# A change to a kernel

A Trainium2 kernel in raw Bass. Each change is traced through the code before it is run; then its result is given, and at the end why.

## The inputs

The reference program's inputs, by name, type and shape:

~~~text
x: float32 [16, 256, 256]
ctx_1024: float32 [16, 256, 256]
mask_BxS2_if1: int32 [16, 256]
L0_attn_w_qkv: float32 [768, 256]
L0_attn_w_proj: float32 [256, 256]
L0_attn_q_norm_w: float32 [16]
L0_attn_k_norm_w: float32 [16]
L0_xattn_Wq: float32 [256, 256]
L0_xattn_Wk: float32 [256, 256]
L0_xattn_Wv: float32 [256, 256]
L0_xattn_Wo: float32 [256, 256]
L0_ffn_routing_token: float32 [256]
L0_ffn_gamma_l: float32 [256]
L0_ffn_w1_l: float32 [128, 256]
L0_ffn_b1_l: float32 [128]
L0_ffn_w2_l: float32 [256, 128]
L0_ffn_b2_l: float32 [256]
L0_ffn_gamma_h: float32 [256]
L0_ffn_w1_h: float32 [1024, 256]
L0_ffn_b1_h: float32 [1024]
L0_ffn_w2_h: float32 [256, 1024]
L0_ffn_b2_h: float32 [256]
~~~

## The kernel

This version passes the check below. Parts that the changes do not touch are left out, as marked.

~~~python
from contextlib import ExitStack
import numpy as np
import concourse.bass as bass
from concourse import mybir
B, T, D, H = 16, 256, 256, 16
HD = D // H
P = 128
TT = T // P
C = D // P
HC = P // HD
TERMS_Q = (0, 0, 0, 1, 1, 2)
TERMS_K = (0, 1, 2, 0, 1, 0)
NPROD = len(TERMS_Q) * HD
ROW_BIAS = NPROD
ROW_MAX = NPROD + 1
K_MAX = ROW_MAX
K_ALL = ROW_MAX + 3
VW = 32
HG = 4
NG = H // HG
NB = T // VW
PG = NG // C
FCH = 9
LIGHT = FCH - 1
BIG = -1e30
NORM_EPS, LN_EPS = 1e-6, 1e-5
def build(nc, io):
    f32, bf16, i32 = mybir.dt.float32, mybir.dt.bfloat16, mybir.dt.int32
    f32r = mybir.dt.float32r
    ALU, ACT, AX = mybir.AluOpType, mybir.ActivationFunctionType, mybir.AxisListType
    ctx = ExitStack()
    with ctx:
        def sb(name, shape, dt=f32):
            return ctx.enter_context(nc.sbuf_tensor(name, shape, dt))
        def sem(name):
            return ctx.enter_context(nc.semaphore(name))
# ... lines 37 to 95 left out
        kb = nc.dram_tensor("kb", [B, T], bf16)
        bank = [ctx.enter_context(nc.psum_tensor(f"bank{i}", [P, 512], f32)) for i in range(8)]
        bankb = [bk[:, :].bitcast(bf16) for bk in bank]
        OT_BANK, FFN_BANK = 3, 4
        QK1_BANK, V_BANK = (4, 7), (None, 5, 7)
        X1T_BANK, XNT_BANK = 6, 7
        MAX_BANK = (None, 3, 7)
        TOK_BANK, DIM_BANK = (5, 7), 5
        PROJ_BANK = (None, 6, 7)
        SPLIT_BANK = (None, (5, 6), (6, 5))
        HIDDEN_BANK = (4, 3)
        def two(name):
            return [None, sem(name + "1"), sem(name + "2")]
# ... lines 109 to 135 left out
        def wait(eng, s, value):
            if isinstance(value, int) and value <= 0:
                return
            eng.wait_ge(s, value)
        def wait_apart(eng, *waits):
            for s, value in waits:
                wait(eng, s, value)
        def tokens(dram, b):
            return dram[bass.ds(b, 1)].rearrange("o (t p) d -> p (o t) d", p=P)
        def dims(dram, b):
            return dram[bass.ds(b, 1)].rearrange("o (c p) t -> p (o c) t", p=P)
        def first(b):
            return isinstance(b, int) and b == 0
        def starting(b):
            return b == 0
        def live(b):
            return not isinstance(b, int) or 0 <= b < B
        def iterations(step):
            for i in range(-2, B + 4):
                step(i)
        turns = [turn for i in range(B + 1) for turn in (("S", 1, i), ("S", 2, i - 1), ("T", 1, i), ("T", 2, i - 1))
                 if 0 <= turn[2] < B]
        RING = (0, 1, 2)
        def ring_bank(kind, a, b, h):
            return bank[RING[(H * turns.index((kind, a, b)) + h) % len(RING)]]
        def wait_ring(eng, kind, a, b, h):
            tile = H * turns.index((kind, a, b)) + h - len(RING)
            if tile >= 0:
                before, a0, b0 = turns[tile // H]
                eng.wait_ge((s_mx if before == "S" else s_exp)[a0], H * b0 + tile % H + 1)
        def stack_of(a, b):
            if a == 1 and b == 0:
                return stk[2]
            if a == 2 and b == B - 1:
                return [stk1q2 if b % 2 else stk[1][0], stk[1][1]]
            if a == 1 and b % 2 == 0:
                return [stk1q2, stk[1][1]]
            return stk[a]
        def values_of(a, b):
            return va1[b % 2] if a == 1 else va2
# ... lines 176 to 202 left out
        def _(sp):
            def load(dst, src, s):
                sp.dma_start(dst, src).then_inc(s, 16)
# ... lines 206 to 214 left out
            def stack_parts(a, b, nth, s):
                terms = (TERMS_Q, TERMS_K)[s]
                for part, ready in ((0, s_hi[a]), (1, s_mid[a]), (2, s_split[a])):
                    sp.wait_ge(ready, 2 * b + nth + 1)
                    for r in range(len(terms)):
                        if terms[r] == part:
                            load(stack_of(a, b)[s][r * HD:(r + 1) * HD, :, :], nat[a][s][:, part, :], s_stk[a])
            def stacks(a, b):
# ... lines 223 to 235 left out
                for nth, s in enumerate((None, (0, 1), (1, 0))[a]):
                    if a == 1 and s == 1 and b > 1:
                        sp.wait_ge(s_st[1], H * b)
                    if not (a == 1 and first(b) and s == 1):
                        stack_parts(a, b, nth, s)
            def maxima(a, b):
                sp.wait_ge(s_mT[a], b + 1)
                load(stack_of(a, b)[0][ROW_MAX:ROW_MAX + 3, :, :], mT[a][:, :], s_ml[a])
            def step(i):
# ... lines 245 to 252 left out
                if live(c):
                    maxima(2, c)
                if live(i - 4):
                    sp.wait_ge(s_x[3], TT * (i - 3))
# ... lines 257 to 268 left out
        def _(pe):
            def mm(out, lhsT, rhs, start, stop, check=False):
                return nc.tensor.matmul(out, lhsT, rhs, start=start, stop=stop, skip_group_check=check)
            def tok_proj(out, src, t, w, lo, n):
                for c in range(C):
                    last = mm(out, src[:, c, t * P:(t + 1) * P], w[:, c, lo:lo + n], c == 0, c == C - 1)
                return last
            def halves_proj(out, src, t, w, low_weights=0):
                products = [(x, y, c) for x, y in ((src[0], w[0]), (src[1], w[0]), (src[0], w[1])) for c in range(C)]
                for n, (x, y, c) in enumerate(products):
                    if n == 2 * C and low_weights:
                        pe.wait_ge(s_whalf, low_weights)
                    last = mm(out, x[:, c, t * P:(t + 1) * P], y[:, c, :], n == 0, n == len(products) - 1)
                return last
            def dim_proj(out, w, lo, src):
                for c in range(C):
                    last = mm(out, w[:, c, lo:lo + P], src[:, c, :], c == 0, c == C - 1)
                return last
            def four_transposes(k, src):
                for c in range(C):
                    for t in range(TT):
                        last = nc.tensor.transpose(bank[k][:, c * T + t * P:c * T + (t + 1) * P],
                                                   src[:, t, c * P:(c + 1) * P], idf[:, :])
                return last
            def qk1(b, t):
                pe.wait_ge(s_xlow, b + 1)
                wait(pe, s_qn, TT * b)
                if t == 0 and live(b - 5):
                    pe.wait_ge(s_y[3], b - 4)
                if t == 1 and live(b - 4):
                    pe.wait_ge(s_xnT, b - 3)
                elif t == 1 and live(b - 3):
                    pe.wait_ge(s_mT[2], b - 2)
                halves_proj(bank[QK1_BANK[t]][:, :], xTp, t, wqk1, 2 if first(b) else 0).then_inc(s_qk1, 1)
            def v1(b):
                if first(b):
                    pe.wait_ge(s_whalf, 4)
                if live(b - 2):
                    pe.wait_ge(s_rest[2], 2 * (b - 2) + 1)
                elif live(b - 1):
                    pe.wait_ge(s_rest[1], 2 * (b - 1) + 1)
                for t in range(TT):
                    last = halves_proj(bank[V_BANK[1]][:, t * D:(t + 1) * D], xTp, t, wv1)
                last.then_inc(s_v[1], 1)
            def transpose_x1(b):
                pe.wait_ge(s_x[1], TT * (b + 1))
                four_transposes(X1T_BANK, xo[1]).then_inc(s_x1t, 1)
# ... lines 316 to 329 left out
            def v2(b):
                if live(b - 1):
                    pe.wait_ge(s_y[2], b)
                elif live(b + 2):
                    pe.wait_ge(s_qn, TT * (b + 3))
                for t in range(TT):
                    last = halves_proj(bank[V_BANK[2]][:, t * D:(t + 1) * D], ctxp, t, wv2)
                last.then_inc(s_v[2], 1)
            def q2(b):
                pe.wait_ge(s_x1T, b + 1)
                for c in range(C):
                    last = dim_proj(bank[SPLIT_BANK[2][0]][:, c * T:(c + 1) * T], wq2, c * P, x1T)
                last.then_inc(s_nat[2], 1)
            def transpose_xn(b):
                pe.wait_ge(s_xn, TT * (b + 1))
                if live(b + 1):
                    pe.wait_ge(s_mT[2], b + 2)
                four_transposes(XNT_BANK, xn).then_inc(s_xnt, 1)
            def hidden(b, j):
                if j == 0:
# ... lines 350 to 352 left out
                    if live(b + 4):
                        pe.wait_ge(s_qn, TT * (b + 4) + 1)
                    else:
                        wait(pe, s_y[3], b)
                elif j == 1:
                    if live(b + 1):
                        pe.wait_ge(s_oT[2], NG * (b + 2))
                    else:
                        wait(pe, s_g, FCH * b)
                else:
                    pe.wait_ge(s_g, FCH * b + j - 1)
                out = bank[HIDDEN_BANK[j % 2]][:, 0:T]
                products = [(w, x, c) for w, x in ((w1h, xnh), (w1h, xnl), (w1l, xnh)) for c in range(C)]
# ... lines 366 to 368 left out
            def transpose_qk1(b):
                pe.wait_ge(s_rope, TT * (b + 1))
                if live(b - 3):
                    pe.wait_ge(s_onT[2], b - 2)
                pe.wait_ge(s_va[1], b + 1)
                four_transposes(SPLIT_BANK[1][0], qr[:, :, 0:D]).then_inc(s_nat[1], 1)
                if live(b - 2):
                    pe.wait_ge(s_rest[2], 2 * (b - 1))
                wait(pe, s_rest[1], 2 * b)
                four_transposes(SPLIT_BANK[1][1], qr[:, :, D:2 * D]).then_inc(s_nat[1], 1)
            def scores(a, b, h):
                if h == 0:
                    if a == 1 and b <= 1:
                        pe.wait_ge(s_rows, 3 * (b + 1))
                    elif a == 1 and b == 2:
                        pe.wait_ge(s_rows, 7)
                    pe.wait_ge(s_stk[a], 16 * NSTK[a] * (b + 1))
# ... lines 386 to 389 left out
                if on_pe:
                    blocks = out[:, 0:3 * P].rearrange("p (k t) -> p k t", k=3)
                    mm(blocks[:, 0:3:2, :], idb[:, :], cmaskb[:, :, :], True, False, True)
                mm(out[:, 0:P], q[0:K_MAX, h, 0:P], kk[0:K_MAX, h, 0:P], not on_pe, not on_pe, True)
                mm(out[:, P:3 * P], q[0:K_MAX, h, P:T], kk[0:K_MAX, h, :], not on_pe, True, True)\
                    .then_inc(s_s[a], 1)
            def transpose_max(a, b):
                pe.wait_ge(s_mp[a], b + 1)
                if a == 2:
                    pe.wait_ge(s_va[2], b + 1)
                else:
                    if live(b - 3):
                        pe.wait_ge(s_g, FCH * (b - 3) + LIGHT)
                    if live(b - 2):
                        pe.wait_ge(s_oT[2], NG * (b - 1))
# ... lines 405 to 408 left out
            def scores_t(a, b, h):
                if h == 0:
                    pe.wait_ge(s_ml[a], 16 * (b + 1))
                wait_ring(pe, "T", a, b, h)
                out = ring_bank("T", a, b, h)
                q, kk = stack_of(a, b)
                mm(out[:, 0:T], kk[0:K_ALL, h, 0:P], q[0:K_ALL, h, :], True, True)
                mm(out[:, T:3 * P], kk[0:K_ALL, h, P:T], q[0:K_ALL, h, P:T], True, True).then_inc(s_st[a], 1)
            def values(a, b, gr):
                pe.wait_ge(s_prob[a], H * b + HG * (gr + 1))
                if gr == 0:
# ... lines 420 to 424 left out
                    elif live(b - 2):
                        pe.wait_ge(s_g, FCH * (b - 1))
                else:
                    pe.wait_ge(s_oT[a], NG * b + gr)
                v = values_of(a, b)
                for key in range(2):
                    for j in range(HG):
                        h = HG * gr + j
                        out = bank[OT_BANK][VW * j:VW * (j + 1), :]
                        if key == 0:
                            mm(out[:, 0:T], v[:, 0, h, :], pr[:, h % (2 * HG), 0:T], True, False, True)
                        else:
                            last = mm(out[:, P:T], v[:, 1, h, :], pr[:, h % (2 * HG), T:3 * P], False, True, True)
                last.then_inc(s_pv[a], 1)
            def out_tokens(b):
                pe.wait_ge(s_oT[2], NG * (b + 1))
                for t in range(TT):
                    if t == 0:
                        if live(b + 3):
                            pe.wait_ge(s_va[1], b + 4)
                        elif live(b + 1):
                            pe.wait_ge(s_rest[2], 2 * (b + 1) + 1)
                        else:
                            wait(pe, s_onT[2], b)
                    else:
                        if live(b + 3):
                            pe.wait_ge(s_qn, TT * (b + 4))
                        else:
                            wait(pe, s_xnT, b)
                    for gr in range(NG):
# ... lines 455 to 457 left out
            def out_dims(b):
                pe.wait_ge(s_on[2], TT * (b + 1))
                four_transposes(DIM_BANK, on[2]).then_inc(s_ont, 1)
            def out_proj(a, b):
                if first(b):
                    pe.wait_ge(s_wcross, 16 * N_CROSS)
                if a == 1:
                    if live(b + 1):
                        pe.wait_ge(s_rest[1], 2 * (b + 2))
                    else:
                        pe.wait_ge(s_rest[2], 2 * b)
                    pe.wait_ge(s_onT[1], C * (b + 1))
                else:
                    pe.wait_ge(s_onT[2], b + 1)
                for t in range(TT):
                    last = tok_proj(bank[PROJ_BANK[a]][:, t * D:(t + 1) * D], onT[a], t, (None, wo1, wo2)[a], 0, D)
                last.then_inc(s_o[a], 1)
            def ffn_out(b, t, j):
                if t == 0 and j == 0:
                    pe.wait_ge(s_g, FCH * (b + 1))
                last = mm(bank[FFN_BANK][:, t * D:(t + 1) * D], g[:, j, t * P:(t + 1) * P], w2[:, j, :],
                          j == 0, j == FCH - 1)
                if t == TT - 1 and j == FCH - 1:
                    last.then_inc(s_o[3], 1)
            def phase(heads, others):
                for h in range(H + 1):
                    for other in others.get(h, []):
                        other()
                    if heads and h < H:
                        heads(h)
            def step(i):
                s, c, f, l = i, i - 1, i - 2, i - 3
                others = {}
                def add(at, fn, *args):
                    others.setdefault(at, []).append(lambda: fn(*args))
                if live(c):
                    add(X1T_AT, transpose_x1, c)
# ... lines 495 to 499 left out
                    add(OUT2_AT[1], out_tokens, f)
                    add(OUT2_AT[2], out_dims, f)
                    add(OUT2_AT[3], out_proj, 2, f)
                if live(l):
                    for j in range(FCH):
                        add(HIDDEN_AT[j], hidden, l, j)
                phase((lambda h: scores(1, s, h)) if live(s) else None, others)
                others = {}
                if first(i + 1):
                    add(0, qk1, i + 2, 0)
                    add(0, qk1, i + 2, 1)
                if live(i + 1):
                    add(QKT_AT, transpose_qk1, i + 1)
                if live(s):
                    add(MAX1_AT, transpose_max, 1, s)
                if live(c):
                    add(V2_AT, v2, c)
                if live(l):
                    for j in range(FCH):
                        add(FFN0_AT[j], ffn_out, l, 0, j)
                phase((lambda h: scores(2, c, h)) if live(c) else None, others)
                others = {}
                if live(c):
                    add(MAX2_AT, transpose_max, 2, c)
                if live(f):
                    add(XNT_AT, transpose_xn, f)
                if live(l):
                    for j in range(FCH):
                        add(FFN1_AT[j], ffn_out, l, 1, j)
                if live(s):
                    for gr in range(NG - 1):
                        add(HG * gr + VALUES_AFTER, values, 1, s, gr)
                phase((lambda h: scores_t(1, s, h)) if live(s) else None, others)
                others = {}
                if live(s):
                    add(K2_AT, k2, s)
                    add(OUT1_AT[0], values, 1, s, NG - 1)
                if live(i + 2) and not first(i + 1):
                    add(QK1_AT[0], qk1, i + 2, 0)
                if live(i + 2) and not first(i + 1):
                    add(QK1_AT[1], qk1, i + 2, 1)
                if live(s):
                    add(OUT1_AT[1], out_proj, 1, s)
                if live(i + 2):
                    add(V1_AT, v1, i + 2)
                if live(c):
                    for gr in range(NG - 1):
                        add(HG * gr + VALUES_AFTER, values, 2, c, gr)
                phase((lambda h: scores_t(2, c, h)) if live(c) else None, others)
            pe.wait_ge(s_whalf, 1)
            pe.wait_ge(s_const, 1)
            iterations(step)
        @block.scalar
        def _(act):
            def copy(out, in_):
                return nc.scalar.activation(out, in_, ACT.Copy)
            def copy_v(a, b):
                act.wait_ge(s_v[a], b + 1)
                wait(act, s_pv[a], NG * (b - 1) if a == 1 else NG * b)
                copy(values_of(a, b)[:, :, :, 0:HD], bank[V_BANK[a]][:, :].rearrange("p (t h d) -> p t h d", t=TT, h=H))\
                    .then_inc(s_va[a], 1)
            def copy_dims(dst, k):
                return copy(dst[:, :, :], bank[k][:, :].rearrange("p (c t) -> p c t", c=C))
            def copy_out(b):
                act.wait_ge(s_ont, b + 1)
                wait(act, s_o[2], b)
                copy_dims(onT[2], DIM_BANK).then_inc(s_onT[2], 1)
            def copy_group(a, b, gr):
                act.wait_ge(s_pv[a], NG * b + gr + 1)
                if a == 1:
                    wait(act, s_tok, C * b)
                    wait(act, s_ott, TT * (b - 1))
                elif live(b + 1):
                    act.wait_ge(s_tok, C * (b + 1) + gr // PG + 1)
                else:
                    wait(act, s_ott, TT * b)
                copy(oT[:, gr, :], bank[OT_BANK][:, 0:T]).then_inc(s_oT[a], 1)
            def copy_x1(b):
                act.wait_ge(s_x1t, b + 1)
                wait(act, s_nat[2], 2 * b)
                copy_dims(x1T, X1T_BANK).then_inc(s_x1T, 1)
            def copy_xn(b):
                act.wait_ge(s_xnt, b + 1)
                wait(act, s_h, FCH * b)
                copy_dims(xnh, XNT_BANK).then_inc(s_xnhigh, 1)
            def high_ctx(b):
                act.wait_ge(s_ctxT, 16 * (b + 1))
                wait(act, s_v[2], b)
                copy(ctxp[0][:, :, :], ctxT[:, :, :]).then_inc(s_chigh, 1)
            def high_x(b):
                act.wait_ge(s_xT, 16 * (b + 1))
                wait(act, s_v[1], b)
                copy(xTp[0][:, :, :], xT[:, :, :]).then_inc(s_xhigh, 1)
            def exponential(a, b, h):
                act.wait_ge(s_st[a], H * b + h + 1)
                if h >= 2 * HG:
                    act.wait_ge(s_pv[a], NG * b + h // HG - 1)
                elif a == 1:
                    wait(act, s_pv[2], NG * (b - 1) - 2 + h // HG + 1)
                    wait(act, s_pv[1], NG * b)
                elif live(b + 1):
                    act.wait_ge(s_pv[1], NG * (b + 1) + 3 + h // HG)
                else:
                    act.wait_ge(s_pv[2], NG * (b - 1) + 3 + h // HG)
                nc.scalar.activation(pr[:, h % (2 * HG), :], ring_bank("T", a, b, h)[:, 0:3 * P], ACT.Exp, scale=HD ** -0.5)\
                    .then_inc(s_exp[a], 1)
            def gelu(b, j):
                act.wait_ge(s_h, FCH * b + j + 1)
                if j == 0:
                    if first(b):
                        act.wait_ge(s_wffn, 16 * N_FFN)
                        act.wait_ge(s_w1, 1)
                    wait(act, s_o[3], b)
                nc.scalar.activation(g[:, j, :], bank[HIDDEN_BANK[j % 2]][:, 0:T], ACT.Gelu, bias=b1[:, j:j + 1])\
                    .then_inc(s_g, 1)
            def load_ffn():
                load(w1raw[:, :, 0:LIGHT * P], io["w1h"].rearrange(chunks, p=P), s_wffn)
                load(w1raw[:, :, LIGHT * P:FCH * P], io["w1l"].rearrange(chunks, p=P), s_wffn)
                load(w2[:, 0:LIGHT, :], io["w2h"].rearrange(chunks, p=P), s_wffn)
                load(w2[:, LIGHT, :], io["w2l"], s_wffn)
                load(b1[:, 0:LIGHT], io["b1h"], s_wffn)
                load(b1[:, LIGHT:FCH], io["b1l"], s_wffn)
                load(gam[:, :, :], io["gam"], s_wffn)
                load(b2[:, :, :], io["b2"].rearrange("(o s) d -> o s d", o=1).to_broadcast([P, 2, D]), s_wffn)
            def step(i):
# ... lines 625 to 631 left out
                if live(c):
                    high_part(2, c, 0, 1)
                for j in range(FCH):
                    if j == COPY2_AT and live(f):
                        copy_out(f)
                    if j == MIDQ_AT and live(c):
                        mid_part(2, c, 0, 1)
                    if live(l):
                        gelu(l, j)
                wait(act, s_warm, i + 2)
                nc.scalar.activation(warm[:, :], minus_half[:, 0:1], ACT.Exp).then_inc(s_warm, 1)
                if first(i + 1):
                    high_x(i + 2)
                if live(i + 1):
                    high_part(1, i + 1, 0, 0)
                    high_part(1, i + 1, 1, 1)
                if first(i + 1):
                    stack_keys(i + 1, 0)
                    squares(i + 2, 0)
                    squares(i + 2, 1)
                    stack_keys(i + 1, 1)
                    stack_keys(i + 1, 2)
                if live(c):
                    copy_v(2, c)
                if live(i + 2) and not first(i + 1):
                    high_x(i + 2)
                if live(s):
                    high_ctx(s)
                for h in range(H):
                    if live(s):
                        if h % HG == 0 and h >= 2 * HG:
                            copy_group(1, s, h // HG - 2)
                        exponential(1, s, h)
                    if h == COPY_XN_AT and live(f):
                        copy_xn(f)
                for h in range(H):
                    if live(s):
                        if h == COPY1_AT[0]:
                            copy_group(1, s, NG - 2)
                        if h == COPY1_AT[1]:
                            high_part(2, s, 1, 0)
                        if h == COPY1_AT[2]:
                            copy_group(1, s, NG - 1)
                    for t in range(TT):
                        if h == SQ_AT[t] and live(i + 2) and not first(i + 1):
                            squares(i + 2, t)
                    if live(c):
                        if h % HG == 0 and h >= 2 * HG:
                            copy_group(2, c, h // HG - 2)
                        exponential(2, c, h)
                    if h == COPY_V1_AT and live(i + 2):
                        copy_v(1, i + 2)
                if first(i + 1):
                    act.wait_ge(s_stk[1], 16 * NSTK[1])
                    load_ffn()
            def squares(b, t):
                act.wait_ge(s_qk1, TT * b + t + 1)
                wait(act, s_ss, TT * b)
                wait(act, s_rope, TT * b)
                nc.scalar.activation(sq[:, t, :], bank[QK1_BANK[t]][:, :], ACT.Square).then_inc(s_sq, 1)
            def high_part(a, b, s, nth):
                act.wait_ge(s_nat[a], 2 * b + nth + 1)
                wait(act, s_stk[a], 16 * NSTK[a] * b)
                copy(nat[a][s][:, 0, :], bank[SPLIT_BANK[a][s]][:, :]).then_inc(s_hi[a], 1)
            def mid_part(a, b, s, nth):
                act.wait_ge(s_rest[a], 2 * b + nth + 1)
                copy(nat[a][s][:, 1, :], rest[:, :]).then_inc(s_mid[a], 1)
            def load(dst, src, s):
                act.dma_start(dst, src).then_inc(s, 16)
            def stack_keys(b, part):
                act.wait_ge((s_hi, s_mid, s_split)[part][1], 2 * b + 2)
                for r in range(len(TERMS_K)):
                    if TERMS_K[r] == part:
                        load(stack_of(1, b)[1][r * HD:(r + 1) * HD, :, :], nat[1][1][:, part, :], s_stk[1])
# ... lines 706 to 711 left out
        def _(dve):
            V = nc.vector
            def take_rest(a, b, s, nth):
                dve.wait_ge(s_hi[a], 2 * b + nth + 1)
                n = nat[a][s]
                if nth == 1:
                    dve.wait_ge(s_split[a], 2 * b + 1)
                elif a == 1:
                    wait(dve, s_split[2], 2 * (b - 1))
                elif live(b + 1):
                    dve.wait_ge(s_split[1], 2 * (b + 2))
                else:
                    dve.wait_ge(s_split[2], 2 * b)
                V.tensor_tensor(rest[:, :], bank[SPLIT_BANK[a][s]][:, :], n[:, 0, :], ALU.subtract)\
                    .then_inc(s_rest[a], 1)
            def split_rest(a, b, s, nth):
                n = nat[a][s]
                dve.wait_ge(s_rest[a], 2 * b + nth + 1)
                V.tensor_copy(n[:, 1, :], rest[:, :]).then_inc(s_mid[a], 1)
                low_part(a, b, s, nth)
            def low_part(a, b, s, nth):
                n = nat[a][s]
                dve.wait_ge(s_mid[a], 2 * b + nth + 1)
                V.tensor_tensor(n[:, 2, :], rest[:, :], n[:, 1, :], ALU.subtract).then_inc(s_split[a], 1)
            def split(a, b, s, nth):
                take_rest(a, b, s, nth)
                split_rest(a, b, s, nth)
            cm = cmask[:, :, :].rearrange("p k t -> p (k t)")
            def maxima(a, b, between):
                for h in range(H):
                    if h in between:
                        between[h]()
                    scored = ring_bank("S", a, b, h)
                    dve.wait_ge(s_s[a], H * b + h + 1)
                    if a in MASKED_ON_PE:
                        V.tensor_reduce(mx3[:, h, :], scored[:, 0:3 * P].rearrange("p (k t) -> p k t", k=3),
                                        AX.X, ALU.max, negate=True).then_inc(s_mx[a], 1)
                        continue
                    for t, lo, hi in ((0, 0, P), (1, P, 3 * P)):
                        masked = scored[:, lo:hi]
                        last = V.tensor_tensor_reduce(out=masked, in0=masked, in1=cm[:, 2 * P - (hi - lo):2 * P],
                                                      scale=1.0, scalar=-3e38, op0=ALU.add, op1=ALU.max,
                                                      accum_out=mx2[:, t, h:h + 1])
                    last.then_inc(s_mx[a], 1)
            def max_parts(a, b):
                dve.wait_ge(s_mx[a], H * (b + 1))
                if a in MASKED_ON_PE:
                    V.tensor_copy(nm[a][:, 0, :], mx3[:, :, 0])
                    V.tensor_tensor(nm[a][:, 1, :], mx3[:, :, 1], mx3[:, :, 2], ALU.min).then_inc(s_nm[a], 1)
                else:
                    V.tensor_scalar(nm[a][:, :, :], mx2[:, :, :], -1.0, None, ALU.mult).then_inc(s_nm[a], 1)
                dve.wait_ge(s_nm[a], 4 * b + 1)
                wait(dve, s_mt[a], b)
                V.tensor_copy(mp[a][:, :, 0, :], nm[a][:, :, :]).then_inc(s_nm[a], 1)
                dve.wait_ge(s_nm[a], 4 * b + 2)
                V.tensor_tensor(nr[a][:, :, :], nm[a][:, :, :], mp[a][:, :, 0, :], ALU.subtract).then_inc(s_nm[a], 1)
                dve.wait_ge(s_nm[a], 4 * b + 3)
                V.tensor_copy(mp[a][:, :, 1, :], nr[a][:, :, :]).then_inc(s_nm[a], 1)
                dve.wait_ge(s_nm[a], 4 * b + 4)
                V.tensor_tensor(mp[a][:, :, 2, :], nr[a][:, :, :], mp[a][:, :, 1, :], ALU.subtract).then_inc(s_mp[a], 1)
            def max_t(a, b):
                dve.wait_ge(s_mt[a], b + 1)
                wait(dve, s_ml[a], 16 * b)
                V.tensor_copy(mT[a][:, :], bankb[MAX_BANK[a]][0:3 * H, 0:T]).then_inc(s_mT[a], 1)
            def divide_pair(b, pair):
                n = C * b + pair + 1
                groups = slice(PG * pair, PG * (pair + 1))
                dve.wait_ge(s_oT[1], NG * b + PG * (pair + 1))
                wait(dve, s_on[1], n - C)
                wait(dve, s_onT[1], n - C)
                V.transpose(tok[:, groups, :].rearrange("p g t -> p (g t)"),
                            oT[:, groups, :].rearrange("p g t -> p (g t)")).then_inc(s_tok, 1)
                dve.wait_ge(s_tok, n)
                o = tok[:, groups, :].rearrange("p g (k w) -> p g k w", w=VW)
                V.reciprocal(rden[1][:, groups, :], o[:, :, :, HD]).then_inc(s_rd[1], 1)
                dve.wait_ge(s_rd[1], n)
                V.tensor_tensor(on[1][:, pair, :].rearrange("p (k g d) -> p g k d", g=PG, d=HD), o[:, :, :, 0:HD],
                                rden[1][:, groups, :].rearrange("p g (k o) -> p g k o", o=1)
                                .to_broadcast([P, PG, NB, HD]), ALU.mult).then_inc(s_on[1], 1)
                dve.wait_ge(s_on[1], n)
                wait(dve, s_o[1], b)
                V.transpose(onT[1][:, pair, :], on[1][:, pair, :]).then_inc(s_onT[1], 1)
            def normalise_cross_heads(b):
                for t in range(TT):
                    dve.wait_ge(s_ott, TT * b + t + 1)
                    o = bank[TOK_BANK[t]][:, :].rearrange("p (h w) -> p h w", w=VW)
                    V.reciprocal(rden[2][:, t, :], o[:, :, HD]).then_inc(s_rd[2], 1)
                    dve.wait_ge(s_rd[2], TT * b + t + 1)
                    wait(dve, s_ont, b)
                    V.tensor_tensor(on[2][:, t, :].rearrange("p (h d) -> p h d", d=HD), o[:, :, 0:HD],
                                    rden[2][:, t, :].rearrange("p (h o) -> p h o", o=1).to_broadcast([P, H, HD]),
                                    ALU.mult).then_inc(s_on[2], 1)
            def add_residual(a, b, k, resid):
                dve.wait_ge(s_o[a], b + 1)
                wait(dve, s_x[a], TT * b)
                V.tensor_tensor(y[a][:, :, :], bank[k][:, :].rearrange("p (t d) -> p t d", t=TT), resid[:, :, :], ALU.add)\
                    .then_inc(s_y[a], 1)
            def statistics(a, b):
                dve.wait_ge(s_y[a], b + 1)
                for t in range(TT):
                    V.bn_stats(st[a][:, t, :], y[a][:, t, :]).then_inc(s_bn[a], 1)
                wait(dve, s_rs[a], b)
                if a == 2:
                    wait(dve, s_p2, b)
                for t in range(TT):
                    dve.wait_ge(s_bn[a], TT * b + t + 1)
                    V.bn_aggr(mv[a][:, t, :], st[a][:, t, :]).then_inc(s_mv[a], 1)
            def layer_norm(a, b):
                dve.wait_ge(s_rs[a], b + 1)
                if a == 1:
                    wait(dve, s_x1t, b)
                    wait(dve, s_x1c, b)
                elif a == 2:
                    wait(dve, s_x2b, b)
                else:
                    wait(dve, s_out, 16 * b)
                for t in range(TT):
                    V.tensor_scalar(xo[a][:, t, :], y[a][:, t, :], mv[a][:, t, 0:1], rstd[a][:, t:t + 1],
                                    ALU.subtract, ALU.mult).then_inc(s_x[a], 1)
            def scale2(b):
                dve.wait_ge(s_sc2, b + 1)
                wait(dve, s_xnt, b)
                dve.wait_ge(s_x[2], TT * (b + 1))
                for t in range(TT):
                    V.tensor_scalar(xn[:, t, :], xo[2][:, t, :], rr2[:, t:t + 1], None, ALU.mult).then_inc(s_xn, 1)
            def sum_squares(b, t):
                dve.wait_ge(s_sq, TT * b + t + 1)
                V.tensor_reduce(ss[:, t, :], sq[:, t, :].rearrange("p (h d) -> p h d", d=HD), AX.X, ALU.add)\
                    .then_inc(s_ss, 1)
            def roots_qk(b):
                dve.wait_ge(s_ss, TT * (b + 1))
                n = NEWTON * b
                V.tensor_scalar(ms[:, :, :], ss[:, :, :], 1.0 / HD, NORM_EPS, ALU.mult, ALU.add).then_inc(s_new, 1)
                dve.wait_ge(s_new, n + 1)
                V.tensor_scalar(nt[:, :, :].bitcast(i32), ms[:, :, :].bitcast(i32), 1, None, ALU.logical_shift_right)\
                    .then_inc(s_new, 1)
                dve.wait_ge(s_new, n + 2)
                V.tensor_scalar(rr[:, :, :].bitcast(i32), nt[:, :, :].bitcast(i32), -1.0, float(0x5F3759DF),
                                ALU.mult, ALU.add).then_inc(s_new, 1)
            def newton(b, k):
                n = NEWTON * b + 3 * k
                dve.wait_ge(s_new, n + 3)
                V.tensor_tensor(nt[:, :, :], rr[:, :, :], rr[:, :, :], ALU.mult).then_inc(s_new, 1)
                dve.wait_ge(s_new, n + 4)
                V.scalar_tensor_tensor(out=nt[:, :, :], in0=ms[:, :, :], scalar=-0.5, in1=nt[:, :, :],
                                       op0=ALU.mult, op1=ALU.mult).then_inc(s_new, 1)
                dve.wait_ge(s_new, n + 5)
                V.scalar_tensor_tensor(out=rr[:, :, :], in0=nt[:, :, :], scalar=1.5, in1=rr[:, :, :],
                                       op0=ALU.add, op1=ALU.mult).then_inc(s_new, 1)
            def scale_qk(b, t):
                dve.wait_ge(s_new, NEWTON * (b + 1))
                wait(dve, s_rope, TT * b)
                V.tensor_tensor(qn[:, t, :].rearrange("p (h d) -> p h d", d=HD),
                                bank[QK1_BANK[t]][:, :].rearrange("p (h d) -> p h d", d=HD),
                                rr[:, t, :].rearrange("p (h o) -> p h o", o=1).to_broadcast([P, 2 * H, HD]),
                                ALU.mult).then_inc(s_qn, 1)
            def scale_w1():
                dve.wait_ge(s_wffn, 16 * N_FFN)
                for c in range(C):
                    for which, lo, hi in ((0, 0, LIGHT * P), (1, LIGHT * P, FCH * P)):
                        w = w1raw[:, c, lo:hi]
                        V.tensor_scalar(w, w, gam[:, which, c:c + 1], None, ALU.mult)\
                            .then_inc(s_scaled, 1)
                V.tensor_tensor(b2sum[:, :], b2[:, 0, :], b2[:, 1, :], ALU.add).then_inc(s_scaled, 1)
                dve.wait_ge(s_scaled, N_SCALED)
                V.tensor_copy(w1h[:, :, :], w1raw).then_inc(s_halved, 1)
                dve.wait_ge(s_halved, 1)
                V.tensor_tensor(w1l[:, :, :], w1raw, w1h[:, :, :].bitcast(f32), ALU.subtract).then_inc(s_w1, 1)
            def low_xn(b):
                dve.wait_ge(s_xnhigh, b + 1)
                wait(dve, s_h, FCH * b)
                V.tensor_tensor(xnl[:, :, :], bank[XNT_BANK][:, :].rearrange("p (c t) -> p c t", c=C),
                                xnh[:, :, :].bitcast(f32), ALU.subtract).then_inc(s_xnT, 1)
            def step(i):
                s, c, f, l = i, i - 1, i - 2, i - 3
                def scaled(t):
                    if live(i + 1) and not first(i):
                        scale_qk(i + 1, t)
                def normalise_cross():
                    if live(f):
                        normalise_cross_heads(f)
                def split_cross_q():
                    if live(c):
                        take_rest(2, c, 0, 1)
                def low_cross_q():
                    if live(c):
                        low_part(2, c, 0, 1)
                if live(s):
                    maxima(1, s, {QN_AT[0]: lambda: scaled(0), QN_AT[1]: lambda: scaled(1),
                                  NORM2_AT: normalise_cross, SPLITQ_AT: split_cross_q, LOWQ_AT: low_cross_q})
                    max_parts(1, s)
                else:
                    scaled(0)
                    scaled(1)
                    split_cross_q()
                    normalise_cross()
                    low_cross_q()
                if starting(i + 1):
                    rotate(dve, V, i + 1)
                def residual_cross():
                    if live(f):
                        dve.wait_ge(s_x1c, f + 1)
                        add_residual(2, f, PROJ_BANK[2], x1c)
                def max_rows():
                    if live(s):
                        max_t(1, s)
                def statistics_cross():
                    if live(f):
                        statistics(2, f)
                if live(c):
                    maxima(2, c, {RESID2_AT: residual_cross, MAXT_AT: max_rows, STAT2_AT: statistics_cross})
                    max_parts(2, c)
                else:
                    residual_cross()
                    max_rows()
                    statistics_cross()
                if live(f):
                    layer_norm(2, f)
                if live(c):
                    max_t(2, c)
                if live(i + 1):
                    split(1, i + 1, 0, 0)
                if live(f):
                    scale2(f)
                if live(i + 1):
                    split(1, i + 1, 1, 1)
                if first(i):
                    scale_w1()
                if live(f):
                    low_xn(f)
                if live(l):
                    dve.wait_ge(s_x2b, l + 1)
                    add_residual(3, l, FFN_BANK, x2b)
                    statistics(3, l)
                if live(s):
                    divide_pair(s, 0)
                    take_rest(2, s, 1, 0)
                    divide_pair(s, 1)
                    split_rest(2, s, 1, 0)
                if l == B - 1:
                    layer_norm(3, l)
                if live(i + 2):
                    sum_squares(i + 2, 0)
                    sum_squares(i + 2, 1)
                if live(s):
                    dve.wait_ge(s_x0, 16 * (s + 1))
                    add_residual(1, s, PROJ_BANK[1], x0)
                    statistics(1, s)
                if live(i + 2):
                    roots_qk(i + 2)
                    newton(i + 2, 0)
                if live(s):
                    layer_norm(1, s)
                if live(i + 2):
                    newton(i + 2, 1)
                    newton(i + 2, 2)
                if first(i + 1):
                    scale_qk(i + 2, 0)
                    scale_qk(i + 2, 1)
                    halve_cross()
            def halves(raw, parts, count):
                V.tensor_copy(parts[0][:, :, :], raw).then_inc(s_whalf, 1)
                dve.wait_ge(s_whalf, count + 1)
                V.tensor_tensor(parts[1][:, :, :], raw, parts[0][:, :, :].bitcast(f32), ALU.subtract).then_inc(s_whalf, 1)
            def halve_cross():
                dve.wait_ge(s_wcross, 16 * N_CROSS)
                for n, (w, raw) in enumerate(((wk2, wk2raw), (wv2, wv2raw))):
                    V.tensor_copy(w[0][:, :, :], raw).then_inc(s_chalf, 1)
                    dve.wait_ge(s_chalf, 2 * n + 1)
                    V.tensor_tensor(w[1][:, :, :], raw, w[0][:, :, :].bitcast(f32), ALU.subtract).then_inc(s_chalf, 1)
# ... lines 982 to 1001 left out
        def _(pool):
            G = nc.gpsimd
            two_ones = float(np.array([0x3F803F80], np.uint32).view(np.float32)[0])
            def rows(a, count):
                q, k = stk[a]
                G.memset(k[ROW_BIAS:K_ALL, :, :].bitcast(f32), two_ones).then_inc(s_rows, 1)
                pool.wait_ge(s_rows, count + 1)
                G.memset(q[ROW_BIAS:ROW_BIAS + 1, :, :].bitcast(f32), two_ones).then_inc(s_rows, 1)
                pool.wait_ge(s_rows, count + 2)
                G.memset(k[ROW_BIAS:ROW_BIAS + 1, :, :].bitcast(f32), 0.0).then_inc(s_rows, 1)
                pool.wait_ge(s_rows, count + 3)
            def inverse_deviation(a, b):
                pool.wait_ge(s_mv[a], TT * (b + 1))
                wait(pool, s_rs[a], b)
                G.tensor_scalar(ve[a][:, :], mv[a][:, :, 1], LN_EPS, None, ALU.add).then_inc(s_ve[a], 1)
                power(rstd[a][:, :], ve[a][:, :], s_rs[a], s_ve[a], b)
            def inverse_norm2(b):
                pool.wait_ge(s_rs[2], b + 1)
                wait(pool, s_ss2, b)
                G.tensor_tensor(part2[:, :], mv[2][:, :, 1], rstd[2][:, :], ALU.mult).then_inc(s_p2, 1)
                pool.wait_ge(s_p2, b + 1)
                wait(pool, s_ssm, b)
                G.tensor_tensor(ss2[:, :], part2[:, :], rstd[2][:, :], ALU.mult).then_inc(s_ss2, 1)
                pool.wait_ge(s_ss2, b + 1)
                wait(pool, s_sc2, b)
                G.tensor_scalar(ssm[:, :], ss2[:, :], 1e-24 / D, None, ALU.max).then_inc(s_ssm, 1)
                wait(pool, s_xn, TT * b)
                power(rr2[:, :], ssm[:, :], s_sc2, s_ssm, b)
            def power(out, base, done, ready, b):
                pool.wait_ge(ready, b + 1)
                w = out.shape[-1]
                G.tensor_tensor(out, base, minus_half[:, 0:w], ALU.pow)\
                    .then_inc(done, 1)
            def layer_norm3(b):
                pool.wait_ge(s_mv[3], TT * (b + 1))
                G.tensor_scalar(nmean3[:, :], mv[3][:, :, 0], -1.0, None, ALU.mult).then_inc(s_nm3, 1)
                pool.wait_ge(s_rs[3], b + 1)
                pool.wait_ge(s_nm3, b + 1)
                wait(pool, s_out, 16 * b)
                for t in range(TT):
                    G.tensor_scalar(xo[3][:, t, :], y[3][:, t, :], nmean3[:, t:t + 1], rstd[3][:, t:t + 1],
                                    ALU.add, ALU.mult).then_inc(s_x[3], 1)
            def mask_probs(a, b, between):
                for h in range(H):
                    if h in between:
                        between[h]()
                    wait_apart(pool, (s_exp[a], H * b + h + 1))
                    slot = pr[:, h % (2 * HG), :].rearrange("p (k t) -> p k t", t=P)[:, 0:3:2, :]
                    G.affine_select(out=slot, in_=slot, compare_op=ALU.is_ge, fill=0.0, base=0,
                                    pattern=[[0, 2], [1, P]], channel_multiplier=-1).then_inc(s_prob[a], 1)
            def step(i):
                s, c, f, l = i, i - 1, i - 2, i - 3
                if first(i):
                    pool.wait_ge(s_table, TT * 2 * 4)
                if live(i + 1) and not starting(i + 1):
                    rotate(pool, G, i + 1)
                if live(l):
# ... lines 1059 to 1063 left out
                                    b2sum[:, :].rearrange("p (o d) -> p o d", o=1).to_broadcast([P, TT, D]),
                                    ALU.add).then_inc(s_x2b, 1)
                if live(i + 2):
                    pool.wait_ge(s_xhigh, i + 3)
                    wait(pool, s_v[1], i + 2)
                    G.tensor_tensor(xTp[1][:, :, :], xT[:, :, :], xTp[0][:, :, :].bitcast(f32), ALU.subtract)\
                        .then_inc(s_xlow, 1)
                if first(i + 2) or first(i + 1):
                    pool.wait_ge(s_xlow, i + 3)
                    rows((2, 1)[i + 2], 3 * (i + 2))
                if first(i + 1):
                    G.memset(stk1q2[ROW_BIAS:ROW_BIAS + 1, :, :].bitcast(f32), two_ones).then_inc(s_rows, 1)
                    pool.wait_ge(s_rows, 7)
                if live(s):
                    pool.wait_ge(s_chigh, s + 1)
                    wait(pool, s_v[2], s)
                    G.tensor_tensor(ctxp[1][:, :, :], ctxT[:, :, :], ctxp[0][:, :, :].bitcast(f32), ALU.subtract)\
                        .then_inc(s_clow, 1)
                if live(c):
                    pool.wait_ge(s_x[1], TT * (c + 1))
                    wait(pool, s_y[2], c)
                    G.tensor_copy(x1c[:, :, :], xo[1][:, :, :]).then_inc(s_x1c, 1)
                if live(i - 4) and i - 4 < B - 1:
                    layer_norm3(i - 4)
                if live(f):
                    inverse_deviation(2, f)
                    inverse_norm2(f)
                if live(s):
                    mask_probs(1, s, {})
                roots = {}
                if live(l):
                    roots[RSTD3_AT] = lambda: inverse_deviation(3, l)
                if live(s):
                    roots[RSTD1_AT] = lambda: inverse_deviation(1, s)
                if live(c):
                    mask_probs(2, c, roots)
                else:
                    for h in sorted(roots):
                        roots[h]()
            for m in (idf, idb):
                G.memset(m[:, :], 0.0).then_inc(s_pool, 1)
            G.memset(minus_half[:, :], -0.5)
            G.memset(cmaskb[:, :, :], 0.0)
            G.memset(cmask[:, :, :], 0.0).then_inc(s_pool, 1)
            for v in (*va1, va2):
                G.memset(v[:, :, :, :], 0.0).then_inc(s_pool, 1)
            pool.wait_ge(s_pool, 6)
            for m in (idf, idb):
                G.affine_select(out=m[:, :], in_=m[:, :], compare_op=ALU.not_equal, fill=1.0, base=0,
                                pattern=[[-1, P]], channel_multiplier=1)
            for diag, n in ((cmask[:, 1, :], 1), (cmaskb[:, :, :], 2)):
                G.affine_select(out=diag, in_=diag, compare_op=ALU.is_ge, fill=BIG, base=0,
                                pattern=[[0, 2], [-1, P]][2 - n:], channel_multiplier=1)
            for v in (*va1, va2):
                last = G.memset(v[:, :, :, HD:HD + 1], 1.0)
            last.then_inc(s_const, 1)
            iterations(step)
MASKED_ON_PE = (1, 2)
VALUES_AFTER = 7
X1T_AT, OUT2_AT, Q2_AT = 1, (3, 5, 10, 12), 4
HIDDEN_AT = (6, 6, 8, 8, 11, 11, 14, 14, 16)
QKT_AT, MAX1_AT, V2_AT = 2, 4, 6
FFN0_AT = (3, 5, 7, 8, 9, 10, 11, 12, 13)
MAX2_AT, XNT_AT = 5, 12
FFN1_AT = (0, 1, 2, 3, 4, 6, 8, 9, 10)
K2_AT, OUT1_AT, QK1_AT, V1_AT = 1, (3, 9), (3, 6), 13
MIDQ_AT, COPY2_AT, COPY_XN_AT, COPY_V1_AT = 1, 4, 13, 15
COPY1_AT, SQ_AT = (0, 3, 3), (5, 7)
QN_AT, NORM2_AT, SPLITQ_AT, LOWQ_AT, RESID2_AT, MAXT_AT, STAT2_AT = (1, 2), 5, 6, 8, 1, 3, 6
RSTD3_AT, RSTD1_AT = 3, 13
NSTK = (None, 2 * len(TERMS_Q), 2 * len(TERMS_Q) + 1)
NEWTON = 3 + 3 * 3
N_SELF, N_CROSS, N_FFN = 3, 5, 8
N_SCALED = 2 * C + 1
def kernel(**inputs):
    import numpy as _np
    import concourse.bacc as _bacc
    from concourse import mybir as _mybir
    from concourse.bass_utils import run_bass_kernel_spmd as _run
    a = {k: _np.asarray(v) for k, v in inputs.items()}
    half = HD // 2
    freqs = _np.float32(32.0) ** (-_np.arange(0, HD, 2, dtype=_np.float32) / _np.float32(HD))
    angle = _np.arange(T, dtype=_np.float32)[:, None] * freqs[None, :].astype(_np.float32)
    def by_pairs(w):
        return w.reshape(D, HC, C, HD).transpose(0, 2, 3, 1).reshape(D, D)
    def by_blocks(w):
        return w.reshape(C, PG, HG, HD, D).transpose(0, 2, 1, 3, 4).reshape(D, D)
    arrays = {
        "x": a["x"], "xT": a["x"].transpose(0, 2, 1), "ctxT": a["ctx_1024"].transpose(0, 2, 1),
        "mask": a["mask_BxS2_if1"],
        "wqk1": a["L0_attn_w_qkv"][:2 * D].T, "wv1": a["L0_attn_w_qkv"][2 * D:].T, "wo1": by_blocks(a["L0_attn_w_proj"].T),
        "wq2": by_pairs(a["L0_xattn_Wq"]), "wk2": by_pairs(a["L0_xattn_Wk"]), "wv2": a["L0_xattn_Wv"], "wo2": a["L0_xattn_Wo"],
        "w1h": a["L0_ffn_w1_h"].T, "w1l": a["L0_ffn_w1_l"].T, "w2h": a["L0_ffn_w2_h"].T, "w2l": a["L0_ffn_w2_l"].T,
        "b1h": a["L0_ffn_b1_h"].reshape(FCH - 1, P).T, "b1l": a["L0_ffn_b1_l"].reshape(1, P).T,
        "gam": _np.stack([a["L0_ffn_gamma_h"].reshape(C, P), a["L0_ffn_gamma_l"].reshape(C, P)]).transpose(2, 0, 1),
        "b2": _np.stack([a["L0_ffn_b2_h"], a["L0_ffn_b2_l"]]),
# ... lines 1160 to 1164 left out
    for name, value in arrays.items():
        value = _np.ascontiguousarray(value)
        feed[f"in_{name}"] = value
        io[name] = nc.dram_tensor(f"in_{name}", value.shape, _mybir.dt.from_np(value.dtype), kind="ExternalInput").ap()
    io["out"] = nc.dram_tensor("out_x", (B, T, D), _mybir.dt.float32, kind="ExternalOutput").ap()
# ... lines 1170 to 1173 left out
~~~

## The check

Each version is built for the chip and then run in the instruction-level simulator with its race detector on. The run must end, and the outputs must be finite and agree with the reference within bounds. A version can fail by a data race, a semaphore race, a deadlock, NaN or inf, wrong values, a read of memory that it has not written, or a refusal by the build. The simulator fills memory that was never written with NaN and refuses most reads of bytes that still belong to an earlier tile.

## Change 1, to the kernel above

~~~diff
--- before.py
+++ after.py
@@ -521,7 +521,7 @@
                 others = {}
                 if live(c):
                     add(MAX2_AT, transpose_max, 2, c)
-                if live(f):
+                if live(f) and not live(s):
                     add(XNT_AT, transpose_xn, f)
                 if live(l):
                     for j in range(FCH):
@@ -531,6 +531,8 @@
                         add(HG * gr + VALUES_AFTER, values, 1, s, gr)
                 phase((lambda h: scores_t(1, s, h)) if live(s) else None, others)
                 others = {}
+                if live(f) and live(s):
+                    add(XNT_AT, transpose_xn, f)
                 if live(s):
                     add(K2_AT, k2, s)
                     add(OUT1_AT[0], values, 1, s, NG - 1)
@@ -662,9 +664,11 @@
                         if h % HG == 0 and h >= 2 * HG:
                             copy_group(1, s, h // HG - 2)
                         exponential(1, s, h)
-                    if h == COPY_XN_AT and live(f):
+                    if h == 0 and live(f) and not live(s):
                         copy_xn(f)
                 for h in range(H):
+                    if live(f) and live(s) and h == COPY_XN_AT:
+                        copy_xn(f)
                     if live(s):
                         if h == COPY1_AT[0]:
                             copy_group(1, s, NG - 2)
@@ -919,32 +923,33 @@
                     if live(f):
                         statistics(2, f)
                 if live(c):
-                    maxima(2, c, {RESID2_AT: residual_cross, MAXT_AT: max_rows, STAT2_AT: statistics_cross})
+                    maxima(2, c, {RESID2_AT: residual_cross, MAXT_AT: max_rows})
                     max_parts(2, c)
                 else:
                     residual_cross()
                     max_rows()
-                    statistics_cross()
-                if live(f):
-                    layer_norm(2, f)
+                statistics_cross()
                 if live(c):
                     max_t(2, c)
                 if live(i + 1):
                     split(1, i + 1, 0, 0)
                 if live(f):
-                    scale2(f)
+                    layer_norm(2, f)
                 if live(i + 1):
                     split(1, i + 1, 1, 1)
+                if live(f):
+                    scale2(f)
                 if first(i):
                     scale_w1()
-                if live(f):
-                    low_xn(f)
                 if live(l):
                     dve.wait_ge(s_x2b, l + 1)
                     add_residual(3, l, FFN_BANK, x2b)
                     statistics(3, l)
                 if live(s):
                     divide_pair(s, 0)
+                if live(f):
+                    low_xn(f)
+                if live(s):
                     take_rest(2, s, 1, 0)
                     divide_pair(s, 1)
                     split_rest(2, s, 1, 0)
@@ -1085,11 +1090,15 @@
                     G.tensor_copy(x1c[:, :, :], xo[1][:, :, :]).then_inc(s_x1c, 1)
                 if live(i - 4) and i - 4 < B - 1:
                     layer_norm3(i - 4)
+                roots = {}
                 if live(f):
-                    inverse_deviation(2, f)
-                    inverse_norm2(f)
-                if live(s):
-                    mask_probs(1, s, {})
+                    roots[RSTD2_AT[0]] = lambda: inverse_deviation(2, f)
+                    roots[RSTD2_AT[1]] = lambda: inverse_norm2(f)
+                if live(s):
+                    mask_probs(1, s, roots)
+                else:
+                    for h in sorted(roots):
+                        roots[h]()
                 roots = {}
                 if live(l):
                     roots[RSTD3_AT] = lambda: inverse_deviation(3, l)
@@ -1124,13 +1133,13 @@
 HIDDEN_AT = (6, 6, 8, 8, 11, 11, 14, 14, 16)
 QKT_AT, MAX1_AT, V2_AT = 2, 4, 6
 FFN0_AT = (3, 5, 7, 8, 9, 10, 11, 12, 13)
-MAX2_AT, XNT_AT = 5, 12
+MAX2_AT, XNT_AT = 5, 0
 FFN1_AT = (0, 1, 2, 3, 4, 6, 8, 9, 10)
 K2_AT, OUT1_AT, QK1_AT, V1_AT = 1, (3, 9), (3, 6), 13
-MIDQ_AT, COPY2_AT, COPY_XN_AT, COPY_V1_AT = 1, 4, 13, 15
+MIDQ_AT, COPY2_AT, COPY_XN_AT, COPY_V1_AT = 1, 4, 1, 15
 COPY1_AT, SQ_AT = (0, 3, 3), (5, 7)
 QN_AT, NORM2_AT, SPLITQ_AT, LOWQ_AT, RESID2_AT, MAXT_AT, STAT2_AT = (1, 2), 5, 6, 8, 1, 3, 6
-RSTD3_AT, RSTD1_AT = 3, 13
+RSTD2_AT, RSTD3_AT, RSTD1_AT = (2, 5), 3, 13
 NSTK = (None, 2 * len(TERMS_Q), 2 * len(TERMS_Q) + 1)
 NEWTON = 3 + 3 * 3
 N_SELF, N_CROSS, N_FFN = 3, 5, 8
~~~

### Trace

**Step 1. The hunks.**
- PE, phase 3: `transpose_xn(f)` stays only when `s` is not live. Bank 7 (`XNT_BANK`), `s_xn`, `s_mT[2]`, `s_xnt`.
- PE, phase 4: `transpose_xn(f)` is added at slot `XNT_AT` = 0 when `f` and `s` are live.
- ACT: `copy_xn(f)` moves to the second loop at h = 1 (first loop, h = 0, in the tail). Bank 7, `xnh`, `s_xnt`, `s_h`, `s_xnhigh`.
- DVE: `statistics_cross` leaves `maxima(2, c)`. `layer_norm(2, f)` follows `split(1, i+1, 0, 0)`, `scale2(f)` follows `split(1, i+1, 1, 1)`, and `low_xn(f)` follows `divide_pair(s, 0)`. `s_mv[2]`, `s_rs[2]`, `s_sc2`, `s_xn`, `s_oT[1]`, `s_xnT`.
- Pool: `inverse_deviation(2, f)` and `inverse_norm2(f)` move into `mask_probs(1, s)` at h = 2 and 5.
- Constants: `XNT_AT` 0, `COPY_XN_AT` 1, `RSTD2_AT` (2, 5).

**Step 2. Tail trips, i = 16 and 17 (`s` not live, f = 14, 15).** In phase 3, slot 0 is filled in `add` order: `transpose_max` is at `MAX2_AT` = 5, `transpose_xn` is now at 0. At i = 16: c = 15, f = 14. `transpose_xn(14)` runs `if live(b + 1): pe.wait_ge(s_mT[2], b + 2)`, so it needs `s_mT[2]` ≥ 16.

`s_mT[2]` rises once per `max_t(2, b)`, so 16 needs `max_t(2, 15)`. That function waits `dve.wait_ge(s_mt[a], b + 1)`, that is `s_mt[2]` ≥ 16. No printed line increments `s_mt`; the end of `transpose_max` (lines 405 to 408) is left out. What is printed: `max_t` reads `bankb[MAX_BANK[a]]` after that wait, `transpose_max` consumes `mp` through `s_mp[a]`, and `max_parts` waits `wait(dve, s_mt[a], b)` before it rewrites `mp`. So in the passing code `s_mt[2]` = 16 has to stand for the PE transposes of `mp` for batch 15, which is `transpose_max(2, 15)`.

Does PE reach `transpose_max(2, 15)` before `transpose_xn(14)`? `phase` runs h = 0, 1, …, so slot 0 comes before slot 5. PE blocks at slot 0 on `s_mT[2]` ≥ 16, DVE blocks in `max_t(2, 15)` on a PE step at slot 5. With `XNT_AT` = 12 the order was 5 then 12. This is a cycle on every schedule, provided the run reaches i = 16.

**Step 3. First trips with `f` live: i = 2 (s = 2, c = 1, f = 0), phase 3.** Do the moved Pool roots close a cycle?
- Pool at h = 2 waits `s_mv[2]` ≥ 2, from DVE `statistics(2, 0)`, which follows `max_parts(2, 1)` and needs only phases 1 and 2 of PE.
- Pool h = 0, 1 wait `s_exp[1]` ≥ 33, 34. These need `scores_t(1, 2, h)`, which waits `s_ml[1]` ≥ 48 from SP `maxima(1, 2)`, fed by `max_t(1, 2)` inside `maxima(2, 1)`. The SP order around it (lines 245 to 252) is left out.
- ACT, before the exponentials, runs `high_part(1, 3, 0, 0)`, `high_part(1, 3, 1, 1)`, `copy_v(2, 1)`, `high_x(4)` and `high_ctx(2)`. Their waits (`s_nat[1]`, `s_stk[1]`, `s_v`, `s_pv[2]`, `s_xT`, `s_ctxT`) come from phases 1 and 2 or earlier trips, not from DVE after `layer_norm(2, 0)`.
- DVE `max_t(2, 1)` needs slot 5 of phase 3. PE heads 0 to 4 wait on the ring (`s_mx[2]`, then `s_exp[1]`), all ahead of it.

DVE then gets `s_rs[2]` ≥ 1 and `s_sc2` ≥ 1 from Pool h = 2 and 5. On the printed lines phase 3 advances.

**Step 4. Phase 4 at i = 2.** PE slot 0: `transpose_xn(0)` waits `s_xn` ≥ 2 (`scale2(0)`, met by step 3) and `s_mT[2]` ≥ 2 (`max_t(2, 1)`, earlier on DVE). It runs.

ACT second loop: h = 0 runs `copy_group(1, 2, 2)`, which needs `s_pv[1]` ≥ 11. `values(1, 2, 2)` sits at slot 8 + 7 = 15 of phase 3, so that is met, and `s_oT[1]` becomes 11. `exponential(2, 1, 0)` waits `s_pv[1]` ≥ 4·2 + 3 + 0 = 11, also met. At h = 1 `copy_xn(0)` needs `s_xnt` ≥ 1 and runs.

DVE `divide_pair(2, 0)` waits `s_oT[1]` ≥ 8 + 2 = 10 (PG = 4 // 2 = 2), reached in the first ACT loop at h = 12. `low_xn(0)` then waits `s_xnhigh` ≥ 1 from ACT h = 1. PE slot 6, `qk1(4, 1)`, waits `s_xnT` ≥ 1 from that `low_xn(0)`, which depends on nothing later than slot 0. No cycle here. A middle trip, i = 8, has the same shape: `s_xn` ≥ 14, `s_mT[2]` ≥ 8, `s_xnhigh` ≥ 7, `s_xnT` ≥ 7 for `qk1(10, 1)`.

**Step 5. Bank 7 in the steady trips.** Is the later write ordered against other users?
- Before it: `v2(c)` and `copy_v(2, c)`, then `transpose_max(2, c)` behind `s_va[2]` ≥ c + 1, then `max_t(2, c)`. `transpose_xn` waits `s_mT[2]` ≥ f + 2 = c + 1, which closes that read.
- Readers of the transposed data: ACT `copy_xn`, then DVE `low_xn` behind `s_xnhigh`, so the two engines are not on the bank together. The Trainium skill, "PSUM — Partial Sum Buffer", counts two readers on one bank and quadrant as a collision, and that wait prevents it.
- After it: `qk1(b, 1)` waits `s_xnT` ≥ b − 3 with b = i + 2, equal to f + 1. At i = 14 and 15 `qk1` is absent. The next writer is `out_tokens(i − 1)` with t = 1, which takes the else branch `wait(pe, s_xnT, b)` for b = 13, 14; at i = 15 it is b = 13, and `low_xn(12)` gives 13.
- `k2` (lines 316 to 329) is left out; by `SPLIT_BANK[2][1]` it uses bank 5.

No unordered pair on bank 7.

**Step 6. SBUF buffers of the moved instructions.**
- `xnh`, `xnl`: both writers keep `wait(…, s_h, FCH * b)`.
- `xn`: `scale2` keeps `wait(dve, s_xnt, b)` and `s_x[2]` ≥ 2(b + 1).
- `mv[2]`, `st[2]`: `statistics` keeps `s_y[2]`, `s_rs[2]` ≥ b and `s_p2` ≥ b.
- `rstd[2]`: Pool waits `s_mv[2]` ≥ 2(b + 1), posted by DVE after it had passed `dve.wait_ge(s_x[2], …)` in `scale2(b − 1)`, so the earlier `layer_norm` read is complete. The Pool read in `inverse_norm2(b − 1)` is closed by `pool.wait_ge(s_ss2, b + 1)` of that call.
- `rr2`: `wait(pool, s_xn, TT * b)` is unchanged.
- `rest`: the chain `s_split`, `s_rest`, `s_mid` keeps its order on DVE.

The lambdas capture `f` of the same `step` call and `roots` is rebound only after use. The engines, operands and allocations are unchanged, so the build has nothing new to refuse.

**Step 7. Can anything release the cycle at i = 16?** On DVE the order is `maxima(2, 15)`, `max_parts(2, 15)`, `statistics_cross`, `max_t(2, 15)`, then `layer_norm(2, 14)` and `scale2(14)`. So even the first wait of `transpose_xn(14)`, `s_xn` ≥ 30, lies behind `max_t(2, 15)`. PE stands at phase 3 slot 0 with `s_xn` = 28 and `s_mT[2]` = 15; DVE stands with `s_mt[2]` = 15. ACT stands at `copy_xn(14)` on `s_xnt` ≥ 15. No other engine posts these semaphores on the printed lines, and i = 17 is never reached.

**Step 8. Weighing.** Steps 3 to 6 found no race and no cycle for i = 2 to 15 on the printed lines. Steps 2 and 7 found a PE–DVE cycle at i = 16 that holds on every schedule: `transpose_xn(14)` at slot 0 precedes `transpose_max(2, 15)` at slot 5, while it waits on DVE work that follows that transpose. An earlier race through left-out lines is possible but not shown, and ranks below. The forecast is a deadlock in the tail, at trip i = 16.

Verdict before the run: it deadlocks (chance of passing: 2 in 100).

### Result

The version deadlocked.

~~~text
DeadlockException: Deadlock detected!
simulate(): machine quiescent with 8 timeline(s) still parked — deadlock:
  Core 0: DVE waits for PE, PE waits for DVE.
  Core 0: DVE is stuck at I-16055 (EventSemaphore, just before kernel.py:779): maxT_ready2 (Sem154) is 15 and must be >= 16. PE I-8850 (Matmult, kernel.py:407) would add 1, but comes 12 instructions after I-8837, where PE is stuck.
  Core 0: PE is stuck at I-8837 (EventSemaphore, just before kernel.py:290): xn_ready (Sem206) is 28 and must be >= 30. DVE I-16064 (TensorScalarPtr, kernel.py:840) would add 1, but comes 6 instructions after I-16055, where DVE is stuck; 3 more instructions would add to it.
  Core 0: SP is stuck at I-868 (DMACopy, kernel.py:205): maxT_copied2 (Sem156) is 15 and must be >= 16. DVE I-16056 (TensorCopy, kernel.py:779) would add 1, but comes 1 instruction after I-16055, where DVE is stuck.
  Core 0: ACT is stuck at I-12147 (EventSemaphore, just before kernel.py:557): xnT_ready (Sem207) is 14 and must be >= 15. PE I-8841 (Matmult, kernel.py:290) would add 1, but comes 4 instructions after I-8837, where PE is stuck; 1 more instruction would add to it.
  Core 0: PL is stuck at I-18176 (TensorScalarAffineSelect, kernel.py:1055): exp_ready2 (Sem162) is 240 and must be >= 241. ACT I-12151 (Activation, kernel.py:606) would add 1, but comes 3 instructions after I-12147, where ACT is stuck; 15 more instructions would add to it.
~~~

## Trying a fix

Steps 2 and 7 found this fault: PE, stuck at I-8837, has `xn_ready` 28 of 30, while DVE, stuck at I-16055, has `maxT_ready2` 15 of 16. The shared `XNT_AT` = 0 puts `transpose_xn(14)` before `transpose_max(2, 15)`. Only the tail slot must return behind `MAX2_AT`.

~~~diff
--- before.py
+++ after.py
@@ -523,5 +523,5 @@
                     add(MAX2_AT, transpose_max, 2, c)
                 if live(f) and not live(s):
-                    add(XNT_AT, transpose_xn, f)
+                    add(12, transpose_xn, f)
                 if live(l):
                     for j in range(FCH):
~~~

At i = 16 PE now runs `transpose_max(2, 15)` at slot 5 and the last `ffn_out` at slot 10, then waits for `scale2(14)` at slot 12. DVE can therefore pass `max_t(2, 15)` and post `s_xn`. At i = 17 the same order holds without `c`. The steady trips keep the moved transpose in phase 4. A race or a wait in left-out lines may have been hidden, but the printed bank 7 chain is closed, so passing is likely. Chance of passing: 88 in 100.

The patched version passed the check.

The run confirms that with `transpose_xn` at slot 12 in the tail both last trips end and the check is clean; the patched version was not run on a chip. The patch cures the fault. It gives up only the early tail slot, as `XNT_AT` = 0 still serves phase 4. Any other slot from 6 to 16 would also break this cycle, but none of those was tried. No hunk was tested alone.

## Why change 1 failed

The rule comes from the code: an engine cannot wait on work that is fed by an instruction later in its own stream. The original kernel has the same waits. There `XNT_AT` = 12 put them after slot 5, so the PE transposes that `max_t(2, 15)` waits for were issued first.

A chip would hang too (not run): the Trainium skill, "Debugging Trainium Hangs", lists unsatisfiable semaphore waits as a cause of hangs.

The trace in hindsight. Step 2 decided it: slot 0 before slot 5 at i = 16. It named the second wait, `s_mT[2]` ≥ 16; step 7 added the first one, `s_xn` ≥ 30, which is where PE stood.

The conclusion of step 5 holds, but its clause "at i = 15 it is b = 13" is wrong beside its own `out_tokens(i − 1)`, which gives b = 14 for i = 15. The clause fits only if i is the trip in which `out_tokens` runs, with f = i − 2. `out_tokens(13)` follows `transpose_xn(12)` and needs 13 from `low_xn(12)`; the writer after `transpose_xn(13)` is `out_tokens(14)`, needing 14 from `low_xn(13)`.

Step 2 inferred the left-out increment of `s_mt[2]`; the message confirms that PE posts it. Steps 3 and 5 rested on left-out SP and `k2` lines; the patched version shows no fault there in the simulator.

To carry over. When a slot constant is retuned for a moved step, check every branch that still uses it, the tail trips above all. For each wait of the step at its new slot, confirm that the chain that raises the semaphore does not pass through an instruction at a later slot of the same engine.
